# Attention block mixing top-k sparse and linear attention, with gated feed-forward

A Trainium2 kernel in raw Bass, and a series of changes to it. Each change is traced through the code, then its result is given.

Each engine runs its own instruction stream over the iterations `it` from -2 to `B + 1`, working on several batches at once, with eight units of two heads per batch. The scalar and Pool engines split the normalised q and k into three bf16 parts, and the sync queue spreads these over eight slots in a DRAM buffer, `scratch`, and loads them back as `q_slots` and `k_slots`. The tensor engine forms the scores, transposes and products in PSUM, while the vector, scalar and Pool engines do the top-k selection, exponentials, linear attention and residual sums. Explicit semaphores with counts per batch, unit or tile order the engines against each other. Several buffers alternate between two halves by the parity of the batch or unit.

## The inputs

The reference program's inputs, by name, type and shape:

~~~text
L0_attn_x: float32 [32, 256, 128]
L0_attn_Wqkv: float32 [384, 128]
L0_attn_bqkv: float32 [384]
L0_attn_q_gamma: float32 [8]
L0_attn_q_beta: float32 [8]
L0_attn_k_gamma: float32 [8]
L0_attn_k_beta: float32 [8]
L0_attn_alpha: float32 [16]
L0_attn_Wproj: float32 [128, 128]
L0_attn_bproj: float32 [128]
L0_ffn_W: float32 [8, 128, 128]
L0_ffn_b: float32 [8, 128]
L0_ffn_logits: float32 [8]
L0_ffn_u: float32 [8]
~~~

## The kernel

This version passes the check below. Parts that the changes do not touch are left out, as marked.

~~~python
from contextlib import ExitStack
import numpy as np
import concourse.bass as bass
from concourse import mybir
F32 = mybir.dt.float32
BF16 = mybir.dt.bfloat16
ALU = mybir.AluOpType
ACT = mybir.ActivationFunctionType
AX_X = mybir.AxisListType.X
P = 128
H = 16
D = 8
C = H * D
N = 256
NT = N // P
TOPK = max(1, int(N * 0.05))
LN_EPS = 1e-5
SUM_EPS = 1e-8
Z_EPS = 1e-6
SCORE_SCALE = float(1.0 / np.sqrt(np.float32(D)))
UNITS = H // 2
TILES = 4
QUADS = H // 4
VW = 32
VA = D + 1
REMOVED = -1.0
HUGE = float(2 ** 40)
PARTS = 3
SLOTS = [(0, 0), (0, 1), (0, 2), (1, 0), (1, 1), (1, 2), (2, 0), (2, 1)]
SLOTS_OF = ((slice(0, 3), slice(3, 6), slice(6, 8)), (slice(0, 8, 3), slice(1, 8, 3), slice(2, 8, 3)))
ROWS = len(SLOTS) * D
POOL_TILES = 3
RING = 8
FIRST = 2
X_STEPS = 5
QK_STEPS = 3
def wait(engine, semaphore, value):
    if isinstance(value, int) and value <= 0:
        return None
    return engine.wait_ge(semaphore, value)
def wait_alone(engine, semaphore, value, passed):
    w = wait(engine, semaphore, value)
    if w is not None:
        w.then_inc(passed, 1)
def build(nc, x, Wqkv, bqkv, q_gamma, q_beta, k_gamma, k_beta, alpha, Wproj, bproj, W, bW, logits, u, y):
    B = x.shape[0]
    OPS = W.shape[0]
    assert x.shape[1:] == (N, C) and 2 * ROWS == P
    for side in range(2):
        for p in range(PARTS):
            assert [parts[side] for parts in SLOTS[SLOTS_OF[side][p]]] == [p] * sum(parts[side] == p for parts in SLOTS)
    scratch = nc.dram_tensor("part_slots", (2, H * ROWS, N), BF16, kind="Internal").ap()
    x_t = x.rearrange("b (t p) c -> b p t c", p=P)
    y_t = y.rearrange("b (t p) c -> b p t c", p=P)
    def exists(batch):
        return not isinstance(batch, int) or 0 <= batch < B
    with ExitStack() as ctx:
        def sb(name, shape, dt=F32):
            return ctx.enter_context(nc.sbuf_tensor(name, shape, dt))
        def ps(name, shape, dt=F32):
            return ctx.enter_context(nc.psum_tensor(name, shape, dt))
        def sem(name):
            return ctx.enter_context(nc.semaphore(name))
        ident = sb("ident", [P, P])
        minus_huge = sb("minus_huge", [P, P], BF16)
        own_head = sb("own_head", [P, H, VA])
        ones_row = sb("ones_row", [1, P])
        eps_row = sb("eps_row", [1, H, VA])
        w_in = sb("w_in", [P, 4, P])
# ... lines 70 to 103 left out
        residue = sb("residue", [P, 2, 2, N])
        part = sb("part", [P, PARTS, 2, N], BF16)
        q_slots = sb("q_slots", [P, 2, UNITS, N], BF16)
        k_slots = sb("k_slots", [P, 2, UNITS, N], BF16)
        d_max = sb("d_max", [P, NT * 2 * H])
        d_sub = sb("d_sub", [P, NT * 2 * C])
# ... lines 110 to 129 left out
        kept = sb("kept", [P, 4, 2, NT, N])
        z = sb("z", [P, 2, NT, H])
        oT = sb("oT", [P, 2, QUADS, N])
        den = sb("den", [P, 3, NT, H])
        o_sparse = sb("o_sparse", [P, NT, C])
        o_sum = sb("o_sum", [P, NT, C])
        osT = sb("osT", [P, N])
        proj = sb("proj", [P, NT, C])
        out_sb = sb("out_sb", [P, NT, C])
        score_ps = ps("score_ps", [P, 2, 2, NT, N])
        turn_ps = ps("turn_ps", [P, 2, NT, N])
        pv_ps = ps("pv_ps", [P, 512])
        work_ps = ps("work_ps", [P, 512])
        names = """const_loaded w_loaded x_loaded res_loaded y_stored pool_const pool_step setup_v setup_a setup_p gate_step
            scores_ready top_ready rest_ready next_ready drop_ready e8_ready waits_passed
            exp_done below_pool below_act turn_ready turn_copied pv_ready pv_copied
            x_stats x_mean x_rsqrt_step x_rsqrt_ready x_newton xn_ready
            w_xT xT_copied w_qk_ready sq_ready raw_ready ss_ready qk_rsqrt_step qk_rsqrt_ready qk_newton
            n_step qkn_ready w_qkT qkT_copied part_ready residue_ready slots_written first_loaded slots_loaded
            dmax_ready dsub_ready dexp_ready ksum_ready krec_ready feat_ready
            w_v_ready v_copied w_kv kv_ready w_qfT qfT_copied w_lin linz_step lin_ready
            w_ffn ffn_copied base_ready
            w_turn den_step osp_ready osum_ready w_osT osT_copied w_proj_ready proj_copied
            y_ready""".split()
        s = {n: sem(n) for n in names}
        block = ctx.enter_context(nc.Block())
        def iterations(engine, body):
            first, last = 2, B - 2
            for it in range(-2, first):
                body(it, it % 2)
            with engine.Fori(first, last - 1, 2) as i:
                body(i, 0)
                body(i + 1, 1)
            for it in range(last, B + 2):
                body(it, it % 2)
        assert B % 2 == 0 and B >= 6
        @block.sync
        def _(sp):
            for i, src in enumerate((Wqkv[0:P], Wqkv[P:2 * P], Wqkv[2 * P:3 * P], Wproj)):
                sp.dma_start(w_in[:, i, :], src).then_inc(s["w_loaded"], 16)
            for b in range(2):
                sp.dma_start(x_sb[:, b], x_t[b]).then_inc(s["x_loaded"], 16)
            sp.dma_start(b_row[:, :], bqkv.rearrange("(o c) -> o c", o=1)).then_inc(s["const_loaded"], 16)
            sp.dma_start(b_out[:, :], bproj.rearrange("(o c) -> o c", o=1)).then_inc(s["const_loaded"], 16)
            for i, (g_in, b_in) in enumerate(((q_gamma, q_beta), (k_gamma, k_beta))):
                sp.dma_start(gamma_in[:, i, :], g_in.partition_broadcast(P)).then_inc(s["const_loaded"], 16)
                sp.dma_start(beta_in[:, i, :], b_in.partition_broadcast(P)).then_inc(s["const_loaded"], 16)
            sp.dma_start(mix[:, 0, :], alpha.partition_broadcast(P)).then_inc(s["const_loaded"], 16)
            sp.dma_start(gate[:, 0, :], logits.partition_broadcast(P)).then_inc(s["const_loaded"], 16)
            sp.dma_start(gate[:, 1, :], u.partition_broadcast(P)).then_inc(s["const_loaded"], 16)
            sp.dma_start(w_ops[:, :, :], W.rearrange("o d e -> d o e")).then_inc(s["const_loaded"], 16)
            sp.dma_start(b_ops[:, :, :], bW.rearrange("(a o) e -> a o e", a=1)).then_inc(s["const_loaded"], 16)
            def store(it):
                if exists(it - 2):
                    wait_alone(sp, s["y_ready"], it - 1, s["waits_passed"])
                    sp.dma_start(y_t[it - 2], out_sb[:]).then_inc(s["y_stored"], 16)
            def body(it, par):
                nxt = 1 - par
                if exists(it + 2) and not (isinstance(it, int) and it < 0):
                    wait_alone(sp, s["xn_ready"], NT * (it + 1), s["waits_passed"])
                    sp.dma_start(x_sb[:, par], x_t[it + 2]).then_inc(s["x_loaded"], 16)
                if exists(it):
                    wait_alone(sp, s["base_ready"], it, s["waits_passed"])
                    sp.dma_start(x_res[:], x_t[it]).then_inc(s["res_loaded"], 16)
                if exists(it + 1):
                    wait_alone(sp, s["first_loaded"], 32 * (it + 1), s["waits_passed"])
                    wait_alone(sp, s["slots_loaded"], 32 * (it + 1), s["waits_passed"])
                    for p in range(PARTS):
                        wait_alone(sp, s["part_ready"], PARTS * (it + 1) + p + 1, s["waits_passed"])
                        for side in range(2):
                            slots = SLOTS_OF[side][p]
                            n = len(range(len(SLOTS))[slots])
                            dst = scratch[side].rearrange("(c s) n -> c s n", c=C)[:, slots]
                            sp.dma_start(dst, part[:, p, side, :].unsqueeze(1).to_broadcast([P, n, N])).then_inc(
                                s["slots_written"], 16)
                    wait_alone(sp, s["slots_written"], 16 * 2 * PARTS * (it + 2), s["waits_passed"])
                    wait_alone(sp, s["scores_ready"], UNITS * it, s["waits_passed"])
                    for units, loaded in ((slice(0, FIRST), "first_loaded"), (slice(FIRST, UNITS), "slots_loaded")):
                        for side, dst in enumerate((q_slots, k_slots)):
                            sp.dma_start(dst[:, nxt, units],
                                         scratch[side].rearrange("(g p) n -> p g n", p=P)[:, units]).then_inc(
                                             s[loaded], 16)
                store(it)
            iterations(sp, body)
            sp.wait_ge(s["y_stored"], 16 * B)
        @block.gpsimd
        def _(pool):
            def select(out, op, fill, base_, pattern, mult, n):
                pool.wait_ge(s["pool_step"], n)
                return nc.gpsimd.affine_select(out=out, in_=out, compare_op=op, fill=fill, base=base_,
                                               pattern=pattern, channel_multiplier=mult)
            nc.gpsimd.memset(ident[:], 0.0).then_inc(s["pool_step"], 1)
            nc.gpsimd.memset(minus_huge[:], 0.0).then_inc(s["pool_step"], 1)
            nc.gpsimd.memset(own_head[:], 1.0).then_inc(s["pool_step"], 1)
            nc.gpsimd.memset(ones_row[:], 1.0).then_inc(s["pool_const"], 1)
            nc.gpsimd.memset(v_aug[:], 0.0).then_inc(s["pool_step"], 1)
            select(ident[:], ALU.not_equal, 1.0, 0, [[-1, P]], 1, 4).then_inc(s["pool_const"], 1)
            select(minus_huge[:], ALU.not_equal, -HUGE, 0, [[-1, P]], 1, 4).then_inc(s["pool_const"], 1)
            select(own_head[:], ALU.is_ge, 0.0, 0, [[-D, H], [0, VA]], 1, 4).then_inc(s["pool_step"], 1)
            select(own_head[:], ALU.is_ge, 0.0, D - 1, [[D, H], [0, VA]], -1, 5).then_inc(s["pool_const"], 1)
            for par in range(2):
# ... lines 231 to 238 left out
            def halves(ap):
                return ap.rearrange("p (t f) -> p t f", t=NT)
            def heads(ap):
                return ap.rearrange("p (g d) -> p g d", d=D)
            def spread(ap):
                return ap.unsqueeze(2).to_broadcast([P, NT * 2 * H, D])
            def refine(rsqrt, kind, n):
                v, r, half, out = (rsqrt[:, i] for i in range(4))
                nc.gpsimd.tensor_tensor(half, half, v, ALU.mult).then_inc(s[kind + "_newton"], 1)
                wait_alone(pool, s[kind + "_newton"], n + 1, s["waits_passed"])
                nc.gpsimd.tensor_scalar(half, half, -1.0, 1.5, ALU.mult, ALU.add).then_inc(s[kind + "_newton"], 1)
                pool.wait_ge(s[kind + "_newton"], n + 2)
                nc.gpsimd.tensor_tensor(out, r, half, ALU.mult).then_inc(s[kind + "_newton"], 1)
            def normalise(it, n):
                if n == 0:
# ... lines 254 to 257 left out
                    nc.gpsimd.tensor_tensor(heads(qk_a[:]), heads(qk_raw[:]), spread(qk_rsqrt[:, 3]),
                                            ALU.mult).then_inc(s["n_step"], 1)
                else:
                    pool.wait_ge(s["n_step"], 2 * (it + 1) + n)
                    dst, src, other, op, done = (
                        (qk_b, qk_a, gb, ALU.mult, "n_step"), (qkn, qk_b, bb, ALU.add, "qkn_ready"))[n - 1]
                    nc.gpsimd.tensor_tensor(halves(dst[:]), halves(src[:]),
                                            other.unsqueeze(1).to_broadcast([P, NT, 2 * C]),
                                            op).then_inc(s[done], 1)
            def leave(it, p):
                pool.wait_ge(s["part_ready"], PARTS * (it + 1) + p + 1)
                if p == 0:
                    pool.wait_ge(s["qkT_copied"], it + 2)
                else:
                    pool.wait_ge(s["residue_ready"], 2 * (it + 1) + 1)
                src = qkT[:] if p == 0 else residue[:, 0]
                nc.gpsimd.tensor_tensor(residue[:, p], src, part[:, p], ALU.subtract).then_inc(s["residue_ready"], 1)
            def body(it, par):
                nxt = 1 - par
                for u_ in range(UNITS):
# ... lines 278 to 284 left out
                    if exists(it if u_ >= 2 else it - 1):
                        r = (u_ - 2) % RING
                        for t in range(POOL_TILES):
                            wait_alone(pool, s["next_ready"], TILES * (g - 2) + t + 1, s["waits_passed"])
                            nc.gpsimd.tensor_scalar(below[:, r, t, :], e[:, r, t, :],
                                                    next8[:, r, t, TOPK - 9:TOPK - 8], None,
# ... lines 291 to 298 left out
                    if u_ == 3 and exists(it - 2):
                        pool.wait_ge(s["proj_copied"], it - 1)
                        wait(pool, s["y_stored"], 16 * (it - 2))
                        nc.gpsimd.tensor_tensor(out_sb[:], proj[:], base[:, par], ALU.add).then_inc(s["y_ready"], 1)
                    if u_ == 3 and exists(it):
                        pool.wait_ge(s["ffn_copied"], it + 1)
                        pool.wait_ge(s["res_loaded"], 16 * (it + 1))
                        wait(pool, s["y_ready"], it - 1)
                        nc.gpsimd.tensor_tensor(base[:, par], ffn[:], x_res[:],
                                                ALU.add).then_inc(s["base_ready"], 1)
# ... lines 309 to 312 left out
                    if u_ == 3 and exists(it + 2):
# ... lines 314 to 317 left out
                        nc.gpsimd.tensor_tensor(x_shift[:, 0], x_mv[:, :, 0], x_rsqrt[:, 3],
                                                ALU.mult).then_inc(s["x_newton"], 1)
                        wait_alone(pool, s["x_newton"], n + 4, s["waits_passed"])
                        nc.gpsimd.tensor_scalar(x_shift[:, 1], x_shift[:, 0], -1.0, None,
                                                ALU.mult).then_inc(s["x_newton"], 1)
# ... lines 323 to 333 left out
        def _(dve):
            step = [0]
            def setup(ins):
                step[0] += 1
                ins.then_inc(s["setup_p"], 1)
                dve.wait_ge(s["setup_p"], step[0])
# ... lines 340 to 381 left out
            def alone(semaphore, value):
                wait_alone(dve, semaphore, value, s["waits_passed"])
            def body(it, par):
                nxt = 1 - par
                def largest(g, q, t):
                    alone(s["scores_ready"], g + 1)
                    nc.vector.max(top[:, q, t, 1:9], score_ps[:, q, t // 2, t % 2, :]).then_inc(s["top_ready"], 1)
                def remove(u_, t):
                    g1 = it * UNITS + u_ - 1
                    wait(dve, s["next_ready"], TILES * (g1 - 1) + t + 1)
                    alone(s["e8_ready"], g1 + 1)
                    nc.vector.match_replace(rest[:, t, :], e8[:, (u_ - 1) % 2, t, :], e[:, (u_ - 1) % RING, t, :],
                                            REMOVED).then_inc(s["rest_ready"], 1)
                def following(u_, t):
                    alone(s["rest_ready"], TILES * (it * UNITS + u_ - 1) + t + 1)
                    nc.vector.max(next8[:, (u_ - 1) % RING, t, :], rest[:, t, :]).then_inc(s["next_ready"], 1)
                def extra(u_, k):
# ... lines 399 to 423 left out
                    if u_ == 3 and k == 5 and exists(it + 1):
                        dve.wait_ge(s["qkn_ready"], it + 2)
                        nc.vector.tensor_reduce(d_max[:], qkn[:].rearrange("p (g d) -> p g d", d=D), AX_X,
                                                ALU.max).then_inc(s["dmax_ready"], 1)
# ... lines 428 to 501 left out
        def _(act):
# ... lines 503 to 507 left out
            def stage_gate():
                act.wait_ge(s["setup_v"], 6)
                nc.scalar.activation(gate[:, 9, :], gate[:, 3, :], ACT.Exp,
                                     accum_out=gate[:, 5, 0:1]).then_inc(s["gate_step"], 1)
                nc.scalar.activation(gate[:, 10, :], gate[:, 1, :], ACT.Ln).then_inc(s["gate_step"], 1)
                nc.scalar.activation(mix[:, 1, :], mix[:, 0, :], ACT.Exp, scale=-1.0).then_inc(s["gate_step"], 1)
                act.wait_ge(s["gate_step"], 3)
                nc.scalar.activation(gate[:, 5, 1:2], gate[:, 5, 0:1], ACT.Ln)
                nc.scalar.activation(gate[:, 6, :], gate[:, 10, :], ACT.Ln, scale=-1.0).then_inc(s["setup_a"], 1)
            def rsqrt_steps(rsqrt, log, src, scale, kind, n):
                wait(act, s[kind + "_newton"], (X_STEPS if kind == "x" else QK_STEPS) * n)
                nc.scalar.activation(log, src, ACT.Ln, scale=scale, bias=LN_EPS).then_inc(s[kind + "_rsqrt_step"], 1)
                nc.scalar.activation(rsqrt[:, 0], src, ACT.Identity, scale=scale, bias=LN_EPS).then_inc(
                    s[kind + "_rsqrt_ready"], 1)
                act.wait_ge(s[kind + "_rsqrt_step"], 2 * n + 1)
                nc.scalar.activation(rsqrt[:, 1], log, ACT.Exp, scale=-0.5).then_inc(s[kind + "_rsqrt_step"], 1)
                act.wait_ge(s[kind + "_rsqrt_step"], 2 * n + 2)
                nc.scalar.activation(rsqrt[:, 2], rsqrt[:, 1], ACT.Square, scale=float(0.5 ** 0.5)).then_inc(
                    s[kind + "_rsqrt_ready"], 1)
            def body(it, par):
# ... lines 528 to 530 left out
                for u_ in range(UNITS):
                    g = it * UNITS + u_
                    if exists(it if u_ >= 4 else it - 1):
                        wait(act, s["pv_ready"], it * QUADS + (u_ - 8) // 2 + 1)
                        for hh in range(2):
                            act.wait_ge(s["turn_ready"], 2 * (g - 4) + hh + 1)
# ... lines 537 to 541 left out
                    if u_ == 6 and exists(it + 1):
                        act.wait_ge(s["w_v_ready"], it + 2)
                        nc.scalar.copy(v_aug[:, nxt, :, :, 0:D].rearrange("p t h d -> p (t h) d"),
                                       work_ps[:, 0:NT * C].rearrange("p (g d) -> p g d", d=D)).then_inc(
                                           s["v_copied"], 1)
                    if exists(it):
                        act.wait_ge(s["drop_ready"], g + 1)
                        if u_ == 0:
                            wait(act, s["osp_ready"], NT * (it - 1))
                        wait(act, s["turn_ready"], 2 * (g - RING + 1))
                        for t in range(TILES):
                            nc.scalar.activation(e[:, u_ % RING, t, :], score_ps[:, u_ % 2, t // 2, t % 2, :], ACT.Exp,
# ... lines 554 to 556 left out
                        nc.scalar.activation(e8[:, u_ % 2], drop[:, u_ % 2, :, 1:9], ACT.Exp).then_inc(s["e8_ready"], 1)
                    if exists(it if u_ >= 2 else it - 1):
                        r = (u_ - 2) % RING
                        act.wait_ge(s["next_ready"], TILES * (g - 1))
                        for t in range(POOL_TILES, TILES):
                            nc.scalar.activation(below[:, r, t, :], e[:, r, t, :], ACT.Relu, scale=-1.0,
                                                 bias=next8[:, r, t, TOPK - 9:TOPK - 8]).then_inc(s["below_act"], 1)
                    if u_ % 2 == 0 and exists(it if u_ >= 6 else it - 1):
                        act.wait_ge(s["pv_ready"], it * QUADS + (u_ - 6) // 2 + 1)
                        if u_ == 6:
                            wait(act, s["w_turn"], NT * (it - 1))
                        nc.scalar.copy(oT[:, par if u_ >= 6 else nxt, (u_ - 6) // 2 % 4], pv_ps[:, 0:N]).then_inc(
                            s["pv_copied"], 1)
                    if u_ == 0 and exists(it):
                        act.wait_ge(s["w_ffn"], it + 1)
                        wait(act, s["base_ready"], it)
                        nc.scalar.copy(ffn[:], work_ps[:, 0:NT * C].rearrange("p (t c) -> p t c", t=NT)).then_inc(
                            s["ffn_copied"], 1)
                    if u_ == 0 and exists(it + 1):
                        act.wait_ge(s["ss_ready"], it + 2)
                        rsqrt_steps(qk_rsqrt, qk_ln[:], qk_ss[:], 1.0 / D, "qk", it + 1)
                    if u_ == 3 and exists(it + 1):
                        act.wait_ge(s["w_qkT"], it + 2)
                        wait(act, s["residue_ready"], 2 * (it + 1))
                        nc.scalar.copy(qkT[:], work_ps[:].rearrange("p (a n) -> p a n", a=2)).then_inc(
                            s["qkT_copied"], 1)
                        wait(act, s["slots_written"], 16 * 2 * PARTS * (it + 1))
                        nc.scalar.copy(part[:, 0], work_ps[:].rearrange("p (a n) -> p a n", a=2)).then_inc(
                            s["part_ready"], 1)
                    if u_ == 4 and exists(it):
                        act.wait_ge(s["w_qfT"], it + 1)
                        nc.scalar.copy(qfT[:], work_ps[:, 0:N]).then_inc(s["qfT_copied"], 1)
                    if u_ in (4, 5) and exists(it + 1):
                        p = u_ - 3
                        act.wait_ge(s["residue_ready"], 2 * (it + 1) + p)
                        nc.scalar.copy(part[:, p], residue[:, p - 1]).then_inc(s["part_ready"], 1)
                    if u_ == 4 and exists(it + 1):
                        act.wait_ge(s["dsub_ready"], it + 2)
                        sub = d_sub[:].rearrange("p (t a c) -> p t a c", t=NT, a=2)
                        for side, dst, factor in ((0, q_exp[:, nxt], 1.0 / SCORE_SCALE), (1, k_exp[:], 1.0)):
                            nc.scalar.activation(dst, sub[:, :, side, :], ACT.Exp,
                                                 scale=factor).then_inc(s["dexp_ready"], 1)
                    if u_ == 2 and exists(it - 2):
                        act.wait_ge(s["w_proj_ready"], it - 1)
                        wait(act, s["y_ready"], it - 2)
                        nc.scalar.copy(proj[:], work_ps[:, 0:NT * C].rearrange("p (t c) -> p t c", t=NT)).then_inc(
                            s["proj_copied"], 1)
# ... lines 604 to 606 left out
                    if u_ == 5 and exists(it + 2):
                        act.wait_ge(s["x_newton"], X_STEPS * (it + 3))
                        wait(act, s["w_xT"], it + 3)
                        for t in range(NT):
                            nc.scalar.activation(xn[:, t], x_sb[:, par, t], ACT.Identity, scale=x_rsqrt[:, 3, t:t + 1],
# ... lines 612 to 615 left out
                    if u_ == 7 and exists(it + 2):
                        act.wait_ge(s["w_qk_ready"], it + 3)
                        nc.scalar.activation(qk_sq[:], work_ps[:], ACT.Square).then_inc(s["sq_ready"], 1)
                        wait(act, s["n_step"], 2 * (it + 2))
                        nc.scalar.copy(qk_raw[:], work_ps[:]).then_inc(s["raw_ready"], 1)
            iterations(act, body)
        @block.tensor
        def _(pe):
            mm = nc.tensor.matmul
            pe.wait_ge(s["w_loaded"], 16 * 4)
            pe.wait_ge(s["pool_const"], 8)
            for i in range(4):
                last = nc.tensor.transpose(work_ps[:, i * P:(i + 1) * P], w_in[:, i, :], ident[:])
            last.then_inc(s["w_xT"], 1)
            def body(it, par):
                nxt = 1 - par
                def scores(u_):
                    g1 = it * UNITS + u_ + 1
                    side, v_ = (par, u_ + 1) if u_ < UNITS - 1 else (nxt, 0)
                    if v_ == 0:
                        pe.wait_ge(s["first_loaded"], 32 * (it + 2))
                    if v_ == FIRST:
                        pe.wait_ge(s["slots_loaded"], 32 * (it + 1))
                    wait_alone(pe, s["exp_done"], TILES * (g1 - 1), s["waits_passed"])
                    for t in range(TILES):
                        hh, nt = t // 2, t % 2
                        rows = slice(ROWS * hh, ROWS * (hh + 1))
                        last = mm(score_ps[:, v_ % 2, hh, nt, :], q_slots[rows, side, v_, nt * P:(nt + 1) * P],
                                  k_slots[rows, side, v_, :], start=True, stop=True)
                    last.then_inc(s["scores_ready"], 1)
                def turn(u_):
                    g2 = it * UNITS + u_ - 4
                    r = (u_ - 4) % RING
                    pe.wait_ge(s["below_pool"], POOL_TILES * (g2 + 1))
                    pe.wait_ge(s["below_act"], (TILES - POOL_TILES) * (g2 + 1))
                    for hh in range(2):
                        wait(pe, s["turn_copied"], 2 * (g2 - 1) + hh + 1)
                        for nt in range(NT):
                            t = 2 * hh + nt
                            for mc in range(NT):
                                dst = turn_ps[:, hh, mc, nt * P:(nt + 1) * P]
                                keys = slice(mc * P, (mc + 1) * P)
                                mm(dst, e[:, r, t, keys], ident[:], start=True, stop=False, is_transpose=True)
                                last = mm(dst, below[:, r, t, keys], minus_huge[:], start=False, stop=True)
                        last.then_inc(s["turn_ready"], 1)
                def product(u_):
                    quad = it * QUADS + (u_ - 6) // 2
                    side = par if u_ >= 6 else nxt
                    q = (u_ - 6) // 2 % 4
                    pe.wait_ge(s["turn_copied"], 4 * (quad + 1))
                    wait(pe, s["pv_copied"], quad)
                    if u_ in (0, 6):
                        wait(pe, s["osp_ready"], NT * (it - 1) + (1 if u_ == 6 else 0))
                    for mc in range(NT):
                        for j in range(4):
                            v_ = 2 * q + j // 2
                            last = mm(pv_ps[32 * j:32 * (j + 1), 0:N], v_aug[:, side, mc, 4 * q + j, :],
                                      kept[:, v_ % 4, j % 2, mc, :], start=(mc == 0), stop=(mc == NT - 1),
                                      tile_position=(0, 32 * j))
                    last.then_inc(s["pv_ready"], 1)
                def sums(u_):
                    t = (u_ - 5) // 2
                    pe.wait_ge(s["pv_copied"], QUADS * it + (t if exists(it) else 0))
                    if t:
                        pe.wait_ge(s["osp_ready"], NT * (it - 1) + t)
                    for q in range(QUADS):
                        last = nc.tensor.transpose(pv_ps[:, q * P:(q + 1) * P],
                                                   oT[:, nxt, q, t * P:(t + 1) * P], ident[:])
                    last.then_inc(s["w_turn"], 1)
                def early(u_):
                    if u_ == 1 and exists(it - 2):
                        pe.wait_ge(s["osum_ready"], it - 1)
                        if exists(it):
                            pe.wait_ge(s["ffn_copied"], it + 1)
                        else:
                            pe.wait_ge(s["lin_ready"], B)
                            pe.wait_ge(s["proj_copied"], it - 2)
                        for t in range(NT):
                            last = nc.tensor.transpose(work_ps[:, t * P:(t + 1) * P], o_sum[:, t, :], ident[:])
                        last.then_inc(s["w_osT"], 1)
                    if u_ == 5 and exists(it):
                        pe.wait_ge(s["qfT_copied"], it + 1)
                        for t in range(NT):
                            last = mm(work_ps[:, t * H * VA:(t + 1) * H * VA], qfT[:, t * P:(t + 1) * P],
                                      kv[:].rearrange("p h e -> p (h e)"), start=True, stop=True)
                        last.then_inc(s["w_lin"], 1)
                    if u_ == 6 and exists(it + 1):
                        wait(pe, s["part_ready"], PARTS * (it + 1) + 1)
                        wait(pe, s["lin_ready"], it + 1)
                        for t in range(NT):
                            dst = work_ps[:, t * C:(t + 1) * C]
                            mm(dst, xnT[:, nxt, t * P:(t + 1) * P], w_v[:], start=True, stop=False)
                            last = mm(dst, ones_row[:], b_row[:, 2 * C:3 * C], start=False, stop=True)
                        last.then_inc(s["w_v_ready"], 1)
                    if u_ == 7 and exists(it + 2):
                        pe.wait_ge(s["xT_copied"], it + 4)
                        if isinstance(it, int) and it == -2:
                            pe.wait_ge(s["setup_v"], 1)
                        for t in range(NT):
                            dst = work_ps[:, t * 2 * C:(t + 1) * 2 * C]
                            mm(dst, xnT[:, par, t * P:(t + 1) * P], w_qk[:], start=True, stop=False)
                            last = mm(dst, ones_row[:], b_row[:, 0:2 * C], start=False, stop=True)
                        last.then_inc(s["w_qk_ready"], 1)
                def late(u_):
                    if u_ == 0 and exists(it):
                        if exists(it + 1):
                            pe.wait_ge(s["raw_ready"], it + 2)
                        else:
                            pe.wait_ge(s["v_copied"], it + 1)
                        pe.wait_ge(s["setup_v"], 7)
                        for t in range(NT):
                            dst = work_ps[:, t * C:(t + 1) * C]
                            mm(dst, xnT[:, par, t * P:(t + 1) * P], w_sel[:], start=True, stop=False)
                            last = mm(dst, ones_row[:], b_out[:], start=False, stop=True)
                        last.then_inc(s["w_ffn"], 1)
                    if u_ == 1 and exists(it):
                        pe.wait_ge(s["ffn_copied"], it + 1)
                        wait(pe, s["osT_copied"], it - 1)
                        pe.wait_ge(s["feat_ready"], it + 1)
                        for t in range(NT):
                            mm(work_ps[:, 0:H * VA], k_feat[:, t, :], v_aug[:, par, t, :, 0:VA],
                               start=(t == 0), stop=False)
                        last = mm(work_ps[:, 0:H * VA], ones_row[:], eps_row[:].rearrange("o h e -> o (h e)"),
                                  start=False, stop=True)
                        last.then_inc(s["w_kv"], 1)
                    if u_ == 2 and exists(it - 2):
                        pe.wait_ge(s["osT_copied"], it - 1)
                        wait(pe, s["kv_ready"], it + 1 if exists(it) else 0)
                        for t in range(NT):
                            last = mm(work_ps[:, t * C:(t + 1) * C], osT[:, t * P:(t + 1) * P], w_proj[:],
                                      start=True, stop=True)
                        last.then_inc(s["w_proj_ready"], 1)
                    if u_ == 3 and exists(it + 1):
                        wait(pe, s["kv_ready"], it + 1)
                        wait(pe, s["proj_copied"], it - 1)
                        pe.wait_ge(s["qkn_ready"], it + 2)
                        for side in range(2):
                            for t in range(NT):
                                last = nc.tensor.transpose(
                                    work_ps[:, side * N + t * P:side * N + (t + 1) * P],
                                    qkn[:, (2 * t + side) * C:(2 * t + side + 1) * C], ident[:])
                        last.then_inc(s["w_qkT"], 1)
                    if u_ == 4 and exists(it):
                        pe.wait_ge(s["kv_ready"], it + 1)
                        pe.wait_ge(s["dexp_ready"], 2 * it + 1)
                        if exists(it + 1):
                            pe.wait_ge(s["part_ready"], PARTS * (it + 1) + 1)
                        else:
                            pe.wait_ge(s["proj_copied"], it - 1)
                        for t in range(NT):
                            last = nc.tensor.transpose(work_ps[:, t * P:(t + 1) * P], q_exp[:, par, t, :], ident[:])
                        last.then_inc(s["w_qfT"], 1)
                    if u_ == 6 and exists(it + 2):
                        pe.wait_ge(s["xn_ready"], NT * (it + 3))
                        wait(pe, s["v_copied"], it + 2)
                        wait(pe, s["xT_copied"], it + 3)
                        for t in range(NT):
                            last = nc.tensor.transpose(work_ps[:, t * P:(t + 1) * P], xn[:, t, :], ident[:])
                        last.then_inc(s["w_xT"], 1)
                for u_ in range(UNITS):
                    if exists(it if u_ >= 4 else it - 1):
                        turn(u_)
                    if u_ % 2 == 0 and exists(it if u_ >= 6 else it - 1):
                        product(u_)
                    if u_ in (5, 7) and exists(it - 1):
                        sums(u_)
                    early(u_)
                    if exists(it if u_ < UNITS - 1 else it + 1):
                        scores(u_)
                    late(u_)
            iterations(pe, body)
_NAMES = ["L0_attn_x", "L0_attn_Wqkv", "L0_attn_bqkv", "L0_attn_q_gamma", "L0_attn_q_beta", "L0_attn_k_gamma",
          "L0_attn_k_beta", "L0_attn_alpha", "L0_attn_Wproj", "L0_attn_bproj", "L0_ffn_W", "L0_ffn_b",
          "L0_ffn_logits", "L0_ffn_u"]
def kernel(**inputs):
    import concourse.bacc as bacc
    from concourse.bass_utils import run_bass_kernel_spmd
    nc = bacc.Bacc("TRN2", target_bir_lowering=False, num_devices=1)
    arrays, args = {}, []
    for name in _NAMES:
        a = np.ascontiguousarray(inputs[name])
        arrays[f"in_{name}"] = a
        args.append(nc.dram_tensor(f"in_{name}", a.shape, mybir.dt.from_np(a.dtype), kind="ExternalInput").ap())
    shape = arrays["in_L0_attn_x"].shape
    args.append(nc.dram_tensor("out_y", shape, F32, kind="ExternalOutput").ap())
    build(nc, *args)
    result = run_bass_kernel_spmd(nc, [arrays], core_ids=[0])
    return result.results[0]["out_y"]
~~~

## The check

Each version is built for the chip and then run in the instruction-level simulator with its race detector on. The run must end, and the outputs must be finite and agree with the reference within bounds. A version can fail by a data race (a PSUM bank conflict among them), a semaphore race, a deadlock, NaN or inf, wrong values, a read of memory that it has not written, or a refusal by the build. The simulator fills memory that was never written with NaN and refuses most reads of bytes that still belong to an earlier tile.

## Change 1, to the kernel above

~~~diff
--- before.py
+++ after.py
@@ -580,7 +580,7 @@
                         wait(act, s["residue_ready"], 2 * (it + 1))
                         nc.scalar.copy(qkT[:], work_ps[:].rearrange("p (a n) -> p a n", a=2)).then_inc(
                             s["qkT_copied"], 1)
-                        wait(act, s["slots_written"], 16 * 2 * PARTS * (it + 1))
+                        wait(act, s["slots_written"], 16 * 2 * len(SLOTS) * (it + 1))
                         nc.scalar.copy(part[:, 0], work_ps[:].rearrange("p (a n) -> p a n", a=2)).then_inc(
                             s["part_ready"], 1)
                     if u_ == 4 and exists(it):
~~~

The change raises the count of slots_written that the scalar engine awaits before it copies into part[:, 0], from 16 * 2 * PARTS to 16 * 2 * len(SLOTS) per batch. Two things are to be checked: whether slots_written can reach that count before the part_ready increment that follows the wait, and whether every transfer reading the previous batch's part[:, 0] has ended before the copy.

On the sync queue a batch issues two transfers for each of three parts, each with `then_inc(s["slots_written"], 16)`. That is 96 per batch, which is how the sync queue's own wait counts it. At `it` = -1 the scalar engine's value is 0 and `wait` returns `None`, so batch 0 raises `part_ready` to 3 and `slots_written` to 96. At `it` = 0 the new value is 16 * 2 * 8 * 1 = 256. Batch 1's transfers stand behind the sync queue's wait for `part_ready` at 4, and the fourth increment belongs to the copy into `part[:, 0]`, queued behind the scalar engine's wait.

The transfers that read batch 0's `part[:, 0]` are two of its six, so 96 already shows that they have ended. The order holds, with a surplus that cannot be met.

The circle closes: the scalar engine lacks 160 counts that only the transfers of batch 1 and later batches could bring, and the sync queue lacks one `part_ready` from the scalar engine. The tensor engine's `late(4)` also needs `part_ready` at 4, so the kernel deadlocks.

Verdict: it deadlocks.

Result: the version deadlocked.

~~~text
DeadlockException: Deadlock detected!
simulate(): machine quiescent with 21 timeline(s) still parked — deadlock:
  core 0 I-1342: parked on SemWait { wait: SyncWait { sync_type: semaphore, id: 116, ant_name: Some("e8_ready"), wait_mode: sem_ge_imm, wait_value: Some(5), wait_reg: None }, receive_overhead_ns: 11 }
  core 0 I-3265: parked on SemWait { wait: SyncWait { sync_type: semaphore, id: 146, ant_name: Some("slots_written"), wait_mode: sem_ge_imm, wait_value: Some(256), wait_reg: None }, receive_overhead_ns: 8 }
  core 0 I-3267: parked on DeviceAcquire { device: Engine { engine: Activation, component: WAIT_STAGE }, role: OTHER, parts: DeviceParts { mask: 65535, mode: 0 } }
  core 0 I-3269: parked on DeviceAcquire { device: Engine { engine: Activation, component: WAIT_STAGE }, role: OTHER, parts: DeviceParts { mask: 65535, mode: 0 } }
[cut]
~~~

## Change 2, to the kernel above

~~~diff
--- before.py
+++ after.py
@@ -27,7 +27,6 @@
 HUGE = float(2 ** 40)
 PARTS = 3
 SLOTS = [(0, 0), (0, 1), (0, 2), (1, 0), (1, 1), (1, 2), (2, 0), (2, 1)]
-SLOTS_OF = ((slice(0, 3), slice(3, 6), slice(6, 8)), (slice(0, 8, 3), slice(1, 8, 3), slice(2, 8, 3)))
 ROWS = len(SLOTS) * D
 POOL_TILES = 3
 RING = 8
@@ -46,9 +45,6 @@
     B = x.shape[0]
     OPS = W.shape[0]
     assert x.shape[1:] == (N, C) and 2 * ROWS == P
-    for side in range(2):
-        for p in range(PARTS):
-            assert [parts[side] for parts in SLOTS[SLOTS_OF[side][p]]] == [p] * sum(parts[side] == p for parts in SLOTS)
     scratch = nc.dram_tensor("part_slots", (2, H * ROWS, N), BF16, kind="Internal").ap()
     x_t = x.rearrange("b (t p) c -> b p t c", p=P)
     y_t = y.rearrange("b (t p) c -> b p t c", p=P)
@@ -192,17 +188,15 @@
                     wait_alone(sp, s["base_ready"], it, s["waits_passed"])
                     sp.dma_start(x_res[:], x_t[it]).then_inc(s["res_loaded"], 16)
                 if exists(it + 1):
-                    wait_alone(sp, s["first_loaded"], 32 * (it + 1), s["waits_passed"])
                     wait_alone(sp, s["slots_loaded"], 32 * (it + 1), s["waits_passed"])
                     for p in range(PARTS):
                         wait_alone(sp, s["part_ready"], PARTS * (it + 1) + p + 1, s["waits_passed"])
-                        for side in range(2):
-                            slots = SLOTS_OF[side][p]
-                            n = len(range(len(SLOTS))[slots])
-                            dst = scratch[side].rearrange("(c s) n -> c s n", c=C)[:, slots]
-                            sp.dma_start(dst, part[:, p, side, :].unsqueeze(1).to_broadcast([P, n, N])).then_inc(
-                                s["slots_written"], 16)
-                    wait_alone(sp, s["slots_written"], 16 * 2 * PARTS * (it + 2), s["waits_passed"])
+                        for slot, parts in enumerate(SLOTS):
+                            for side in range(2):
+                                if parts[side] == p:
+                                    dst = scratch[side].rearrange("(h s d) n -> s h d n", h=H, d=D)[slot]
+                                    sp.dma_start(dst, part[:, p, side, :]).then_inc(s["slots_written"], 16)
+                    wait_alone(sp, s["slots_written"], 16 * 2 * len(SLOTS) * (it + 2), s["waits_passed"])
                     wait_alone(sp, s["scores_ready"], UNITS * it, s["waits_passed"])
                     for units, loaded in ((slice(0, FIRST), "first_loaded"), (slice(FIRST, UNITS), "slots_loaded")):
                         for side, dst in enumerate((q_slots, k_slots)):
@@ -580,7 +574,7 @@
                         wait(act, s["residue_ready"], 2 * (it + 1))
                         nc.scalar.copy(qkT[:], work_ps[:].rearrange("p (a n) -> p a n", a=2)).then_inc(
                             s["qkT_copied"], 1)
-                        wait(act, s["slots_written"], 16 * 2 * PARTS * (it + 1))
+                        wait(act, s["slots_written"], 16 * 2 * len(SLOTS) * (it + 1))
                         nc.scalar.copy(part[:, 0], work_ps[:].rearrange("p (a n) -> p a n", a=2)).then_inc(
                             s["part_ready"], 1)
                     if u_ == 4 and exists(it):
~~~

The change writes scratch with one transfer per slot and side, orders each head's rows slot by slot, rescales the slots_written counts, and drops SLOTS_OF and the sync queue's first_loaded wait. Two things are to be checked: whether the first_loaded transfers have finished reading scratch before it is rewritten, and whether q_slots and k_slots hold the same slot and channel on each row.

The loads of units 0 and 1 read `scratch` and add 32 per batch to `first_loaded`. Before its first write in iteration `it`, the sync queue waits for `part_ready` at 3 * (it + 1) + 1. The scalar engine raises that behind its wait for `w_qkT` at `it + 2`. The tensor engine raises `w_qkT` in `late(3)`, after `scores(7)` of iteration `it - 1` waited for `first_loaded` at 32 * (it + 1). The Trainium skill, "TensorE: Matmul & The Clock Gate", says matmuls start and complete in program order. The chain therefore ends those reads before the rewrite; the `slots_loaded` wait covers the other units.

Channel c = 8h + d of slot s now goes to row 64h + 8s + d. A unit takes 128 rows, so each head keeps its 64. Row 8s + d of a head holds part `SLOTS[s][0]` of channel d in `q_slots` and `SLOTS[s][1]` in `k_slots`, and each slot is written once per side. The contraction adds the same products. Sixteen transfers add 256, which both `slots_written` waits use.

Verdict: it passes the check.

Result: the version passed the check.

## Change 3, on top of change 2

~~~diff
--- before.py
+++ after.py
@@ -30,7 +30,6 @@
 ROWS = len(SLOTS) * D
 POOL_TILES = 3
 RING = 8
-FIRST = 2
 X_STEPS = 5
 QK_STEPS = 3
 def wait(engine, semaphore, value):
@@ -141,7 +140,7 @@
             exp_done below_pool below_act turn_ready turn_copied pv_ready pv_copied
             x_stats x_mean x_rsqrt_step x_rsqrt_ready x_newton xn_ready
             w_xT xT_copied w_qk_ready sq_ready raw_ready ss_ready qk_rsqrt_step qk_rsqrt_ready qk_newton
-            n_step qkn_ready w_qkT qkT_copied part_ready residue_ready slots_written first_loaded slots_loaded
+            n_step qkn_ready w_qkT qkT_copied part_ready residue_ready slots_written slots_loaded
             dmax_ready dsub_ready dexp_ready ksum_ready krec_ready feat_ready
             w_v_ready v_copied w_kv kv_ready w_qfT qfT_copied w_lin linz_step lin_ready
             w_ffn ffn_copied base_ready
@@ -196,14 +195,15 @@
                                 if parts[side] == p:
                                     dst = scratch[side].rearrange("(h s d) n -> s h d n", h=H, d=D)[slot]
                                     sp.dma_start(dst, part[:, p, side, :]).then_inc(s["slots_written"], 16)
+                        if p == 1:
+                            store(it)
                     wait_alone(sp, s["slots_written"], 16 * 2 * len(SLOTS) * (it + 2), s["waits_passed"])
                     wait_alone(sp, s["scores_ready"], UNITS * it, s["waits_passed"])
-                    for units, loaded in ((slice(0, FIRST), "first_loaded"), (slice(FIRST, UNITS), "slots_loaded")):
-                        for side, dst in enumerate((q_slots, k_slots)):
-                            sp.dma_start(dst[:, nxt, units],
-                                         scratch[side].rearrange("(g p) n -> p g n", p=P)[:, units]).then_inc(
-                                             s[loaded], 16)
-                store(it)
+                    for side, dst in enumerate((q_slots, k_slots)):
+                        sp.dma_start(dst[:, nxt], scratch[side].rearrange("(g p) n -> p g n", p=P)).then_inc(
+                            s["slots_loaded"], 16)
+                else:
+                    store(it)
             iterations(sp, body)
             sp.wait_ge(s["y_stored"], 16 * B)
         @block.gpsimd
@@ -574,7 +574,7 @@
                         wait(act, s["residue_ready"], 2 * (it + 1))
                         nc.scalar.copy(qkT[:], work_ps[:].rearrange("p (a n) -> p a n", a=2)).then_inc(
                             s["qkT_copied"], 1)
-                        wait(act, s["slots_written"], 16 * 2 * len(SLOTS) * (it + 1))
+                        wait(act, s["slots_written"], 16 * 2 * PARTS * (it + 1))
                         nc.scalar.copy(part[:, 0], work_ps[:].rearrange("p (a n) -> p a n", a=2)).then_inc(
                             s["part_ready"], 1)
                     if u_ == 4 and exists(it):
@@ -627,9 +627,7 @@
                     g1 = it * UNITS + u_ + 1
                     side, v_ = (par, u_ + 1) if u_ < UNITS - 1 else (nxt, 0)
                     if v_ == 0:
-                        pe.wait_ge(s["first_loaded"], 32 * (it + 2))
-                    if v_ == FIRST:
-                        pe.wait_ge(s["slots_loaded"], 32 * (it + 1))
+                        pe.wait_ge(s["slots_loaded"], 32 * (it + 2))
                     wait_alone(pe, s["exp_done"], TILES * (g1 - 1), s["waits_passed"])
                     for t in range(TILES):
                         hh, nt = t // 2, t % 2
@@ -773,9 +771,9 @@
                         product(u_)
                     if u_ in (5, 7) and exists(it - 1):
                         sums(u_)
-                    early(u_)
                     if exists(it if u_ < UNITS - 1 else it + 1):
                         scores(u_)
+                    early(u_)
                     late(u_)
             iterations(pe, body)
 _NAMES = ["L0_attn_x", "L0_attn_Wqkv", "L0_attn_bqkv", "L0_attn_q_gamma", "L0_attn_q_beta", "L0_attn_k_gamma",
~~~

The change merges the first_loaded and slots_loaded loads, moves store between parts, lowers the scalar engine's slots_written threshold to the PARTS count, and runs early after scores. Two things are to be checked: whether transfers reading part[:, 0] have ended before the scalar engine overwrites it, and whether no wait inside scores depends on work that early now issues after it.

A batch's sixteen transfers add 256 to `slots_written`, so the scalar engine's 96 * (it + 1) does not cover them. The sync queue, however, waits for 256 * (it + 1) in iteration `it - 1` before it loads `q_slots` and `k_slots`. Those two loads raise `slots_loaded` to 32 * (it + 1), which `scores(7)` of that iteration awaits. The tensor engine, completing matmuls in program order, then raises `w_qkT` in `late(3)` of `it`, and the scalar engine awaits `w_qkT` at `it + 2` before the copy. Every reader of `part[:, 0]` has ended by then.

`scores(u_)` waits for `exp_done` through unit `u_ - 1`. `early(1)` and `early(5)` themselves need `ffn_copied` and `qfT_copied`, copies queued behind the exponentials of units 0 and 4. The scalar engine awaits `w_v_ready` and `w_qk_ready` in units 6 and 7, past the exponentials of units 5 and 6. The `slots_loaded` wait in `scores(7)` needs `part_ready` from scalar units 3 to 5, and `y_ready` at `it - 1` through `early(1)` and `late(2)`, all issued earlier. No circle forms.

Verdict: it passes the check.

Result: the version passed the check.

## Change 4, to the kernel above

~~~diff
--- before.py
+++ after.py
@@ -633,9 +633,7 @@
                     g1 = it * UNITS + u_ + 1
                     side, v_ = (par, u_ + 1) if u_ < UNITS - 1 else (nxt, 0)
                     if v_ == 0:
-                        pe.wait_ge(s["first_loaded"], 32 * (it + 2))
-                    if v_ == FIRST:
-                        pe.wait_ge(s["slots_loaded"], 32 * (it + 1))
+                        pe.wait_ge(s["slots_loaded"], 32 * (it + 2))
                     wait_alone(pe, s["exp_done"], TILES * (g1 - 1), s["waits_passed"])
                     for t in range(TILES):
                         hh, nt = t // 2, t % 2
~~~

The change makes scores wait on slots_loaded at v_ == 0 and removes the tensor engine's waits on first_loaded and at FIRST, while the loads stay split. Two things are to be checked: whether units FIRST onward of q_slots and k_slots have landed before scores reads them, and whether units below FIRST, counted by first_loaded, have landed before scores reads them.

Two loads per batch, one each for `q_slots` and `k_slots`, bring units 2 to 7 and add 16 each to `slots_loaded`. `scores(7)` of iteration `it` now waits for 32 * (it + 2), the total through batch `it + 1`, before unit 0 of that batch. Units 2 to 7 are read later on the same queue, so they have landed. The sync queue issues these loads straight after the two counted by `first_loaded`, with no wait between, and `scores(7)` already awaited those two at this point, so the earlier wait closes no circle.

Units 0 and 1 come from two loads issued just before, on the same sync queue. All four loads have 128 as slowest dimension on both sides, so each runs on all 16 DMA engines. The Trainium skill, "DMA: Bandwidth & Descriptors", says that an engine's semaphore increment lands only after every earlier write from that engine. Each engine's increments on `slots_loaded` thus follow its writes of units 0 and 1. The full count shows that these have landed too, although the tensor engine no longer names `first_loaded`.

Verdict: it passes the check.

Result: the version passed the check.

## Change 5, on top of change 2

This one passes the check and is taken as given; later changes start from it.

~~~diff
--- before.py
+++ after.py
@@ -188,6 +188,7 @@
                     wait_alone(sp, s["base_ready"], it, s["waits_passed"])
                     sp.dma_start(x_res[:], x_t[it]).then_inc(s["res_loaded"], 16)
                 if exists(it + 1):
+                    wait_alone(sp, s["first_loaded"], 32 * (it + 1), s["waits_passed"])
                     wait_alone(sp, s["slots_loaded"], 32 * (it + 1), s["waits_passed"])
                     for p in range(PARTS):
                         wait_alone(sp, s["part_ready"], PARTS * (it + 1) + p + 1, s["waits_passed"])
~~~

## Change 6, on top of change 5

~~~diff
--- before.py
+++ after.py
@@ -628,9 +628,7 @@
                     g1 = it * UNITS + u_ + 1
                     side, v_ = (par, u_ + 1) if u_ < UNITS - 1 else (nxt, 0)
                     if v_ == 0:
-                        pe.wait_ge(s["first_loaded"], 32 * (it + 2))
-                    if v_ == FIRST:
-                        pe.wait_ge(s["slots_loaded"], 32 * (it + 1))
+                        pe.wait_ge(s["slots_loaded"], 32 * (it + 2))
                     wait_alone(pe, s["exp_done"], TILES * (g1 - 1), s["waits_passed"])
                     for t in range(TILES):
                         hh, nt = t // 2, t % 2
~~~

The change replaces the tensor engine's first_loaded wait at v_ == 0 and slots_loaded wait at FIRST by one slots_loaded wait at v_ == 0. Two things are to be checked: whether the transfers counted by first_loaded have landed in q_slots and k_slots before scores reads units below FIRST, and whether slots_loaded can reach 32 * (it + 2) without needing those scores.

The sync queue loads units 0 and 1 of `q_slots` and `k_slots` first, on `first_loaded`, then units 2 to 7, on `slots_loaded`. All four loads have a slowest dimension of 128 on both sides, so each uses all 16 DMA engines. By the Trainium skill, "DMA: Bandwidth & Descriptors", an increment is a strongly ordered write that lands after every earlier write of its engine. With `slots_loaded` at 32 * (it + 2), every engine has reported its share of the later loads, so its share of units 0 and 1 has landed as well. `scores` reads written data.

That count comes from batch `it + 1`'s loads. Ahead of them the sync queue awaits the previous batch's loads, `part_ready` through 3 * (it + 2), `slots_written` at 256 * (it + 2) and `scores_ready` at `UNITS * it`. The last covers batches through `it - 1`; the waiting `scores(7)` would raise it to 8 * (it + 1) + 1. The `part_ready` counts come from scalar units 3 to 5, fed by `late(3)`, which precedes `scores(7)`. Nothing waits on itself.

Verdict: it passes the check.

Result: the version passed the check.
